# Selective-scan mixer with gated residual and ternary-weight quantised MLP

A Trainium2 kernel in raw Bass, and a series of changes to it. Each change is traced through the code, then its result is given.

The first `nc.Block()` projects, convolves and activates four batches, stores `u` and the scan's B and C rows to DRAM scratch, and quantises three MLP weight matrices into `wq`. The second block runs 32 scan steps per batch (four quarters of eight). In step k = 32b + 8q + s the scalar engine fills `dA[s % 2]`, the vector engine or Pool fills `dBu[s % 2]`, the vector engine scans into `hh[s % 2]`, Pool multiplies by `cc`, and the tensor engine adds the product into `banks[d]`. The MLP of the previous batch runs interleaved with these steps. Explicit semaphores and the per-turn counters of `Line` order the engines: `s_scan` counts scans, `s_sum` counts tensor-engine sums, and `s_exp`, `s_m1v`, `s_m1p` and `s_m2` count the other stages.

## The inputs

The reference program's inputs, by name, type and shape:

~~~text
x: float32 [4, 512, 512]
ctx_1024: float32 [4, 512, 256]
g_xattn: float32 [1]
g_ffn: float32 [1]
L0_xattn_in_proj_w: float32 [512, 256]
L0_xattn_conv_w: float32 [512, 1, 4]
L0_xattn_conv_b: float32 [512]
L0_xattn_x_proj_w: float32 [48, 512]
L0_xattn_dt_proj_w: float32 [512, 16]
L0_xattn_dt_proj_b: float32 [512]
L0_xattn_A_log: float32 [512, 16]
L0_xattn_D: float32 [512]
L0_ffn_w1: float32 [2048, 512]
L0_ffn_w2: float32 [2048, 512]
L0_ffn_w3: float32 [512, 2048]
~~~

## The kernel

This version passes the check below.

~~~python
from contextlib import ExitStack
import concourse.bass as bass
from concourse import mybir
from concourse.alu_op_type import AluOpType as ALU
ACT = mybir.ActivationFunctionType
AX = mybir.AxisListType
F32 = mybir.dt.float32
BF16 = mybir.dt.bfloat16
U8 = mybir.dt.uint8
P = 128
NB, L, DM = 4, 512, 512
DC = 256
NS, RANK = 16, 16
NE = DM // P
KC = DC // P
FF = 2048
KF = FF // P
NCH = FF // 512
TAPS = 4
WCOLS = DM * FF // P
GN = 2
STEPS = 8
GROUPS = NS // GN
MAGIC = 12582912.0
SMALL_E = 0.015625
POOL_M1 = (1, 3, 5, 7)
class Line:
    def __init__(self, sem, book, name):
        self.sem, self.marks, self.per = sem, book.setdefault(name, {}), book.get(name + " per turn", 1)
        self.book, self.name = book, name
        self.base = self.n = 0
    def turn(self, index):
        self.base, self.n = index * self.per, 0
        return self
    def did(self, ins, mark=None):
        ins.then_inc(self.sem, 1)
        self.n += 1
        if mark is not None:
            self.marks[mark] = self.n
        self.book[self.name + " per turn"] = max(self.n, self.book.get(self.name + " per turn", 0))
    def own(self, eng):
        eng.wait_ge(self.sem, self.base + self.n)
    def need(self, eng, mark, index):
        eng.wait_ge(self.sem, index * self.per + self.marks.get(mark, 1))
def build(nc, book, x, ctx_t, in_w, xp_w, dt_w, weights, consts, out):
    u_dram = nc.dram_tensor("u_scratch", [NB, P, NE, L], F32).ap()
    bc_dram = nc.dram_tensor("bc_scratch", [NB, 2 * NS, L], F32).ap()
    with ExitStack() as ctx:
        def sb(name, shape, dt=F32):
            return ctx.enter_context(nc.sbuf_tensor(name, shape, dt))
        def sem(name):
            return ctx.enter_context(nc.semaphore(name))
        def line(name):
            return Line(sem("s_" + name), book, name)
        wq = sb("wq", [P, 3, WCOLS], BF16)
        dt_all = sb("dt_all", [P, NB, NE, L])
        du_all = sb("du_all", [P, NB, NE, L])
        arena = sb("arena", [P, 22528])
        cst = sb("cst", [P, 96])
        ident = sb("ident", [P, P])
        ident_b = sb("ident_b", [P, P], BF16)
        diag_d = sb("diag_d", [P, NE, P])
        sm = sb("sm", [P, 256])
        banks = [ctx.enter_context(nc.psum_tensor(f"bank{i}", [P, 512], F32)) for i in range(8)]
        def view(at, *shape):
            n = 1
            for m in shape:
                n *= m
            v = arena[:, at:at + n]
            if len(shape) == 2:
                v = v.rearrange("p (a b) -> p a b", a=shape[0])
            if len(shape) == 3:
                v = v.rearrange("p (a b c) -> p a b c", a=shape[0], b=shape[1])
            return v
        dA = [view(0, GN, L), view(1024, GN, L)]
        dBu = [view(2048, GN, L), view(3072, GN, L)]
        hh = [view(4096, GN, L), view(5120, GN, L)]
        bb = [view(6144, GN, L), view(7168, GN, L)]
        cc = [view(8192, GN, L), view(9216, GN, L)]
        x2 = view(10240, NE, L)
        xin = view(12288, NE, L)
        ubuf = view(14336, NE, L)
        hbuf = view(16384, NCH, 512)
        th = [view(18432, 512), view(18944, 512)]
        hq = view(19456, 1024).bitcast(BF16)
        hqT = view(20480, 1024).bitcast(BF16).rearrange("p (a b) -> p a b", a=KF)
        xq = view(21504, 256).bitcast(BF16)
        xqT = view(21760, 256).bitcast(BF16).rearrange("p (a b) -> p a b", a=NE)
        xc = view(22016, 512)
        raw = view(0, WCOLS)
        ctx_sb = view(8192, KC, L)
        ipw = view(9216, KC, DM)
        ee = view(10240, NE, L)
        ln = view(14336, NE, L)
        poly = view(16384, NE, L)
        mask = view(18432, 512).bitcast(U8).rearrange("p (a b) -> p a b", a=NE)
        xpad = [view(18944, 516), view(19460, 516)]
        acc = [view(19976, 512), view(20488, 512)]
        xd = view(21000, 512)
        dtw = view(21512, DM)
        xpw = view(22024, NE, RANK + 2 * NS)
        cw = cst[:, 0:16].rearrange("p (e k) -> p e k", e=NE)
        cb, dtb, dskip = cst[:, 16:20], cst[:, 20:24], cst[:, 24:28]
        a_neg = cst[:, 28:92].rearrange("p (e n) -> p e n", e=NE)
        gates = cst[:, 92:94]
        col = iter(range(256))
        def small(n=1):
            a = next(col)
            for _ in range(n - 1):
                next(col)
            return sm[:, a:a + n]
        one, magic, nhalf = small(), small(), small(16)
        wsum, wabs, wmean, winv = small(8), small(), small(3), small()
        bn6 = small(24).rearrange("p (a b) -> p a b", a=4)
        mv4 = small(8).rearrange("p (a b) -> p a b", a=4)
        xmv = small(32).rearrange("p (a b) -> p a b", a=16)
        rstd, zbias, rstd_h, zbias_h = small(16), small(16), small(16), small(16)
        gx_h, m1d, m2d, g3d = small(), small(), small(), small()
        st6, mv, am, v1, cfac, amx, ri, cs, sa, sbv, sah, kk, k2 = (
            small(6), small(2), small(), small(), small(), small(), small(), small(), small(), small(),
            small(), small(), small())
        amh, ssq, am1, ss1, v2, rh, amhx, csh, fin = (
            small(4), small(4), small(), small(), small(), small(), small(), small(), small(2))
        ones = diag_d[:, 0, :]
        d_cst, d_ctx, d_w, d_x = sem("d_cst"), sem("d_ctx"), sem("d_w"), sem("d_x")
        d_bw, d_uw = sem("d_bw"), sem("d_uw")
        d_b = [sem("d_b0"), sem("d_b1")]
        d_c = [sem("d_c0"), sem("d_c1")]
        d_u, d_xin, d_out = sem("d_u"), sem("d_xin"), sem("d_out")
        s_prep, s_prep_a, s_id, s_du, s_xst = (
            sem("s_prep"), sem("s_prep_a"), sem("s_id"), sem("s_du"), sem("s_xst"))
        FV, FA, FP, FG = line("front_vector"), line("front_scalar"), line("front_tensor"), line("front_pool")
        WV, WA, WP = line("weight_vector"), line("weight_scalar"), line("weight_tensor")
        s_exp, s_m1v, s_m1p, s_scan, s_m2, s_sum, s_seed = (
            sem("s_exp"), sem("s_m1v"), sem("s_m1p"), sem("s_scan"), sem("s_m2"), sem("s_sum"), sem("s_seed"))
        YV, YA, YP = line("gate_vector"), line("gate_scalar"), line("gate_tensor")
        MV, MA, MP, MG = line("mlp_vector"), line("mlp_scalar"), line("mlp_tensor"), line("mlp_pool")
        s_fin = sem("s_fin")
        s_gone = sem("s_gone")
        def plain(eng):
            eng.sem_inc(s_gone, 1)
        def front_tensor(pe, b):
            FP.turn(b)
            pe.wait_ge(d_ctx, 16 * (b + 1))
            for e in range(NE):
                if e >= 2:
                    FA.need(pe, f"ev{e - 2}", b)
                for k in range(KC):
                    mm = pe.matmul(banks[e % 2][:, :], ipw[:, k, e * P:(e + 1) * P], ctx_sb[:, k, :],
                                   start=(k == 0), stop=(k == KC - 1))
                FP.did(mm, f"in{e}")
            for e in range(NE):
                FV.need(pe, f"u{e}", b)
                mm = pe.matmul(banks[2][0:RANK + 2 * NS, :], xpw[:, e, :], du_all[:, b, e, :],
                               start=(e == 0), stop=(e == NE - 1))
            FP.did(mm, "xp")
            FA.need(pe, "xd", b)
            for e in range(NE):
                FP.did(pe.matmul(banks[3 + e][:, :], dtw[0:RANK, e * P:(e + 1) * P], xd[0:RANK, :],
                                 start=True, stop=True), f"dt{e}")
        def front_scalar_a(act, b):
            FA.turn(b)
            def evac(e):
                FP.need(act, f"in{e}", b)
                if e >= 2:
                    FV.need(act, f"u{e - 2}", b)
                act.activation(xpad[e % 2][:, 3:3 + L], banks[e % 2][:, :], ACT.Copy)
                FA.did(act.activation(acc[e % 2], banks[e % 2][:, :], ACT.Identity,
                                      bias=cb[:, e:e + 1], scale=cw[:, e, 3:4]), f"ev{e}")
            def tanh(e):
                FV.need(act, f"conv{e}", b)
                FA.did(act.activation(banks[3 + e][:, :], acc[e % 2], ACT.Tanh), f"th{e}")
            evac(0)
            evac(1)
            tanh(0)
            evac(2)
            tanh(1)
            evac(3)
            tanh(2)
            tanh(3)
            FP.need(act, "xp", b)
            act.wait_ge(d_bw, 16 * (b + 1))
            FA.did(act.activation(xd[0:RANK + 2 * NS, :], banks[2][0:RANK + 2 * NS, :], ACT.Copy), "xd")
        def front_scalar_b(act, b):
            for e in range(NE):
                FP.need(act, f"dt{e}", b)
                act.activation(ee[:, e, :], banks[3 + e][:, :], ACT.Abs, bias=dtb[:, e:e + 1])
                FA.did(act.activation(dt_all[:, b, e, :], banks[3 + e][:, :], ACT.Relu,
                                      bias=dtb[:, e:e + 1]), f"relu{e}")
            FA.own(act)
            FA.did(act.activation(ee, ee, ACT.Exp, scale=-1.0), "ee")
            FA.own(act)
            FA.did(act.activation(ln, ee, ACT.Ln, bias=one, scale=1.0), "ln")
        def front_vector_a(v, b):
            FV.turn(b)
            def conv(e):
                FA.need(v, f"ev{e}", b)
                for k in (2, 1, 0):
                    if k < 2:
                        FV.own(v)
                    FV.did(v.scalar_tensor_tensor(out=acc[e % 2], in0=xpad[e % 2][:, k:k + L],
                                                  scalar=cw[:, e, k:k + 1], in1=acc[e % 2],
                                                  op0=ALU.mult, op1=ALU.add), f"conv{e}")
            def silu(e):
                FA.need(v, f"th{e}", b)
                FV.did(v.scalar_tensor_tensor(out=du_all[:, b, e, :], in0=banks[3 + e][:, :], scalar=1.0,
                                              in1=acc[e % 2], op0=ALU.add, op1=ALU.mult), f"u{e}")
            conv(0)
            conv(1)
            silu(0)
            conv(2)
            silu(1)
            conv(3)
            silu(2)
            silu(3)
            v.wait_ge(d_x, 16 * (b + 1))
            for e in range(NE):
                FV.did(v.bn_stats(bn6[:, e, :], xin[:, e, :]))
            FV.own(v)
            plain(v)
            for e in range(NE):
                FV.did(v.bn_aggr(mv4[:, e, :], bn6[:, e, :]))
            FV.own(v)
            v.tensor_copy(xmv[:, bass.ds(4 * b, 4), :], mv4).then_inc(s_xst, 1)
        def front_vector_b(v, b):
            FA.need(v, "ee", b)
            FV.did(v.tensor_scalar(mask, ee, SMALL_E, None, ALU.is_lt))
            FA.need(v, "ln", b)
            FG.need(v, "poly", b)
            FV.own(v)
            plain(v)
            FV.did(v.copy_predicated(ln, mask, poly))
            FV.own(v)
            FV.did(v.tensor_tensor(dt_all[:, b, :, :], dt_all[:, b, :, :], ln, ALU.add), "dt")
        def front_pool(g, b):
            FG.turn(b)
            FA.need(g, "ee", b)
            plain(g)
            FG.did(g.tensor_scalar(poly, ee, 1.0 / 3.0, -0.5, ALU.mult, ALU.add))
            FG.own(g)
            FG.did(g.tensor_tensor(poly, poly, ee, ALU.mult))
            FG.own(g)
            plain(g)
            FG.did(g.tensor_scalar(poly, poly, 1.0, 1.0, ALU.mult, ALU.add))
            FG.own(g)
            FG.did(g.tensor_tensor(poly, poly, ee, ALU.mult), "poly")
            FV.need(g, "dt", b)
            g.wait_ge(d_uw, 16 * (b + 1))
            plain(g)
            g.tensor_tensor(du_all[:, b, :, :], du_all[:, b, :, :], dt_all[:, b, :, :], ALU.mult).then_inc(s_du, 1)
        WC = WCOLS // 8
        def weight_scalar_sum(act, w):
            WA.turn(w)
            act.wait_ge(d_w, 16 * (w + 1))
            for c in range(8):
                WA.did(act.activation(wq[:, w, c * WC:(c + 1) * WC], raw[:, c * WC:(c + 1) * WC], ACT.Abs,
                                      accum_out=wsum[:, c:c + 1]), "sum")
        def weight_tensor(pe, w):
            WP.turn(w)
            WA.need(pe, "sum", w)
            WP.did(pe.matmul(banks[7][:, 0:8], ones, wsum, start=True, stop=True), "total")
        def weight_vector_mean(v, w):
            WV.turn(w)
            WP.need(v, "total", w)
            WV.did(v.reduce_sum(wabs, banks[7][:, 0:8], AX.X))
            WV.own(v)
            WV.did(v.tensor_scalar(wabs, wabs, 1.0 / (DM * FF), 1e-5, ALU.mult, ALU.max))
            WV.own(v)
            WV.did(v.tensor_copy(wmean[:, bass.ds(w, 1)], wabs))
            WV.did(v.reciprocal(winv, wabs), "inv")
        def weight_scalar_round(act, w):
            WV.need(act, "inv", w)
            for c in range(4):
                s = slice(c * 2 * WC, (c + 1) * 2 * WC)
                WA.did(act.activation(raw[:, s], raw[:, s], ACT.Identity, bias=magic, scale=winv), f"r{c}")
        def weight_vector_clip(v, w):
            for c in range(4):
                s = slice(c * 2 * WC, (c + 1) * 2 * WC)
                WA.need(v, f"r{c}", w)
                WV.did(v.tensor_scalar(raw[:, s], raw[:, s], MAGIC + 1.0, MAGIC - 1.0, ALU.min, ALU.max))
                WV.own(v)
                WV.did(v.tensor_scalar(wq[:, w, s], raw[:, s], MAGIC, None, ALU.subtract), "quant")
        with nc.Block() as block:
            @block.sync
            def _(sp):
                sp.sem_inc(d_bw, 16)
                sp.dma_start(cst[:, 0:94], consts).then_inc(d_cst, 16)
                sp.dma_start(ctx_sb, ctx_t[0]).then_inc(d_ctx, 16)
                sp.dma_start(ipw, in_w).then_inc(d_cst, 16)
                sp.dma_start(xpw, xp_w).then_inc(d_cst, 16)
                sp.dma_start(dtw[0:RANK, :], dt_w).then_inc(d_cst, 16)
                sp.dma_start(xin, x[0].rearrange("(e p) f -> p e f", p=P)).then_inc(d_x, 16)
                sp.dma_start(raw, weights[0]).then_inc(d_w, 16)
                def scratch(b):
                    FV.need(sp, "u3", b)
                    sp.wait_ge(s_du, b + 1)
                    sp.dma_start(u_dram[b], du_all[:, b, :, :]).then_inc(d_uw, 16)
                    FA.need(sp, "xd", b)
                    sp.dma_start(bc_dram[b], xd[RANK:RANK + 2 * NS, :]).then_inc(d_bw, 16)
                def turn(b):
                    FP.need(sp, "in3", b)
                    sp.dma_start(ctx_sb, ctx_t[b + 1]).then_inc(d_ctx, 16)
                    scratch(b)
                    sp.wait_ge(s_xst, b + 1)
                    sp.dma_start(xin, x[b + 1].rearrange("(e p) f -> p e f", p=P)).then_inc(d_x, 16)
                with sp.Fori(0, 2) as b:
                    turn(b)
                    WV.need(sp, "quant", b)
                    sp.dma_start(raw, weights[b + 1]).then_inc(d_w, 16)
                turn(2)
                scratch(3)
                sp.wait_ge(d_uw, 16 * NB)
                sp.wait_ge(d_bw, 16 * (NB + 1))
            @block.gpsimd
            def _(g):
                g.memset(ident[:, :], 0.0).then_inc(s_id, 1)
                g.sem_inc(s_du, 1)
                g.wait_ge(s_id, 1)
                g.affine_select(out=ident[:, :], in_=ident[:, :], compare_op=ALU.not_equal, fill=1.0,
                                base=0, pattern=[[-1, P]], channel_multiplier=1).then_inc(s_id, 1)
                with g.Fori(0, NB) as b:
                    front_pool(g, b)
                g.wait_ge(s_xst, NB + 1)
                g.tensor_tensor(rstd, rstd_h, nhalf, ALU.pow).then_inc(s_id, 1)
                g.wait_ge(s_id, 3)
            @block.scalar
            def _(act):
                act.wait_ge(s_prep, 2)
                act.activation(a_neg, a_neg, ACT.Exp).then_inc(s_prep_a, 1)
                act.activation(gates, gates, ACT.Tanh).then_inc(s_prep_a, 1)
                with act.Fori(0, 3) as b:
                    front_scalar_a(act, b)
                    weight_scalar_sum(act, b)
                    weight_scalar_round(act, b)
                    front_scalar_b(act, b)
                front_scalar_a(act, 3)
                front_scalar_b(act, 3)
            @block.tensor
            def _(pe):
                pe.wait_ge(d_cst, 64)
                pe.wait_ge(s_prep, 2)
                with pe.Fori(0, 3) as b:
                    front_tensor(pe, b)
                    weight_tensor(pe, b)
                front_tensor(pe, 3)
            @block.vector
            def _(v):
                v.memset(one, 1.0)
                v.memset(magic, MAGIC)
                v.memset(nhalf, -0.5)
                v.memset(ones, 1.0)
                v.memset(xpad[0][:, 0:3], 0.0)
                v.memset(xpad[1][:, 0:3], 0.0).then_inc(s_prep, 1)
                v.wait_ge(d_cst, 64)
                v.tensor_scalar(cst[:, 0:20], cst[:, 0:20], 0.5, None, ALU.mult).then_inc(s_prep, 1)
                v.wait_ge(s_prep, 2)
                with v.Fori(0, 3) as b:
                    front_vector_a(v, b)
                    weight_vector_mean(v, b)
                    weight_vector_clip(v, b)
                    front_vector_b(v, b)
                front_vector_a(v, 3)
                v.wait_ge(s_xst, NB)
                v.tensor_scalar(rstd_h, xmv[:, :, 1], 1e-5, None, ALU.add).then_inc(s_xst, 1)
                front_vector_b(v, 3)
                v.wait_ge(s_prep_a, 2)
                v.tensor_scalar(a_neg, a_neg, -1.0, None, ALU.mult)
                v.tensor_scalar(gx_h, gates[:, 0:1], 0.5, None, ALU.mult)
                v.tensor_scalar(m1d, wmean[:, 0:1], 1.0 / 127.0, None, ALU.mult)
                v.tensor_scalar(m2d, wmean[:, 1:2], 1.0 / 127.0, None, ALU.mult)
                v.scalar_tensor_tensor(out=g3d, in0=wmean[:, 2:3], scalar=1.0 / 127.0, in1=gates[:, 1:2],
                                       op0=ALU.mult, op1=ALU.mult)
                v.wait_ge(s_id, 2)
                v.tensor_copy(ident_b[:, :], ident[:, :])
                for e in range(NE):
                    v.tensor_scalar(diag_d[:, e, :], ident[:, :], dskip[:, e:e + 1], None, ALU.mult)
                v.wait_ge(s_id, 3)
                v.scalar_tensor_tensor(out=zbias, in0=xmv[:, :, 0], scalar=-1.0, in1=rstd,
                                       op0=ALU.mult, op1=ALU.mult).then_inc(s_prep, 1)
                v.wait_ge(s_prep, 3)
                v.tensor_scalar(rstd_h, rstd, 0.5, None, ALU.mult)
                v.tensor_scalar(zbias_h, zbias, 0.5, None, ALU.mult).then_inc(s_prep, 1)
                v.wait_ge(s_prep, 4)
                v.memset(dA[0][:, :, 0:1], 0.0)
                v.memset(dA[1][:, :, 0:1], 0.0).then_inc(s_prep, 1)
                v.wait_ge(s_prep, 5)
        def m1(eng, b, q, s, s_done):
            k, d = 32 * b + 8 * q + s, s % NE
            eng.wait_ge(d_b[s // NE], 16 * (4 * b + q + 1))
            plain(eng)
            ins = eng.tensor_tensor(dBu[s % 2], du_all[:, b, d, :].unsqueeze(1).to_broadcast([P, GN, L]),
                                    bb[s // NE], ALU.mult)
            ins.then_inc(s_done, 1)
        N_POOL, N_VEC = len(POOL_M1), STEPS - len(POOL_M1)
        def step_vector(v, b, q, s):
            k = 32 * b + 8 * q + s
            if s not in POOL_M1:
                v.wait_ge(s_scan, k + 1)
                m1(v, b, q, s, s_m1v)
                done = N_VEC * (4 * b + q) + len([i for i in range(s + 1) if i not in POOL_M1])
                v.wait_ge(s_m1v, done)
            else:
                v.wait_ge(s_m1p, N_POOL * (4 * b + q) + len([i for i in POOL_M1 if i <= s]))
            v.wait_ge(s_exp, k + 1)
            v.wait_ge(s_sum, k + 1)
            v.tensor_tensor_scan(hh[s % 2].rearrange("p a b -> p (a b)"), dA[s % 2].rearrange("p a b -> p (a b)"),
                                 dBu[s % 2].rearrange("p a b -> p (a b)"), 0.0, ALU.mult, ALU.add).then_inc(s_scan, 1)
        def step_pool(g, b, q, s):
            k = 32 * b + 8 * q + s
            if s + 1 in POOL_M1:
                g.wait_ge(s_scan, k + 2)
                m1(g, b, q, s + 1, s_m1p)
            g.wait_ge(s_scan, k + 3)
            g.wait_ge(d_c[s // NE], 16 * (4 * b + q + 1))
            g.tensor_tensor(hh[s % 2], hh[s % 2], cc[s // NE], ALU.mult).then_inc(s_m2, 1)
        def step_tensor(pe, b, q, s):
            k, d = 32 * b + 8 * q + s, s % NE
            pe.wait_ge(s_m2, k + 1)
            for j in range(GN):
                mm = pe.matmul(banks[d][:, :], ident[:, :], hh[s % 2][:, j, :], start=False, stop=False,
                               skip_group_check=True)
            mm.then_inc(s_sum, 1)
        def exps(act, b, q, s):
            k, d = 32 * b + 8 * q + s, s % NE
            act.wait_ge(s_scan, k + 1)
            for j in range(GN):
                n = q * 2 * GN + (s // NE) * GN + j
                ins = act.activation(dA[s % 2][:, j, 1:L], dt_all[:, b, d, 1:L], ACT.Exp,
                                     scale=a_neg[:, d, bass.ds(n, 1)])
            ins.then_inc(s_exp, 1)
        def seed_tensor(pe, b):
            pe.wait_ge(d_u, 16 * (b + 1))
            for d in range(NE):
                mm = pe.matmul(banks[d][:, :], diag_d[:, d, :], ubuf[:, d, :], start=True, stop=False,
                               skip_group_check=True)
            mm.then_inc(s_seed, 1)
        def gate_scalar(act, b):
            YA.turn(b)
            act.wait_ge(s_seed, b + 1)
            act.wait_ge(d_xin, 16 * (b + 1))
            for d in range(NE):
                act.activation(hbuf[:, d, :], xin[:, d, :], ACT.Identity,
                               bias=zbias[:, bass.ds(4 * b + d, 1)], scale=rstd[:, bass.ds(4 * b + d, 1)])
                YA.did(act.activation(ubuf[:, d, :], xin[:, d, :], ACT.Tanh,
                                      bias=zbias_h[:, bass.ds(4 * b + d, 1)],
                                      scale=rstd_h[:, bass.ds(4 * b + d, 1)]), f"z{d}")
        def gate_vector(v, b):
            YV.turn(b)
            for d in range(NE):
                YA.need(v, f"z{d}", b)
                YV.did(v.scalar_tensor_tensor(out=ubuf[:, d, :], in0=ubuf[:, d, :], scalar=1.0,
                                              in1=hbuf[:, d, :], op0=ALU.add, op1=ALU.mult), f"sz{d}")
            for d in range(NE):
                v.wait_ge(s_sum, 32 * b + 32 - NE + d + 3)
                if d == 0:
                    YV.own(v)
                YV.did(v.tensor_tensor(hbuf[:, d, :], banks[d][:, :], ubuf[:, d, :], ALU.mult), f"g{d}")
            for t in range(NE):
                YP.need(v, f"t{t}", b)
                YV.did(v.scalar_tensor_tensor(out=x2[:, t, :], in0=banks[6 + t % 2][:, :], scalar=gx_h,
                                              in1=xin[:, t, :], op0=ALU.mult, op1=ALU.add), f"x{t}")
        def gate_tensor(pe, b):
            YP.turn(b)
            YV.need(pe, "g3", b)
            for t in range(NE):
                if t >= 2:
                    YV.need(pe, f"x{t - 2}", b)
                for d in range(NE):
                    mm = pe.transpose(banks[6 + t % 2][:, d * P:(d + 1) * P],
                                      hbuf[:, d, t * P:(t + 1) * P], ident[:, :])
                YP.did(mm, f"t{t}")
        bankA, bankB, bankT, bankO = banks[4], banks[5], banks[6][:, :].bitcast(BF16), banks[7]
        w1q = wq[:, 0, :].rearrange("p (k n) -> p k n", k=NE)
        w2q = wq[:, 1, :].rearrange("p (k n) -> p k n", k=NE)
        w3q = wq[:, 2, :].rearrange("p (k n) -> p k n", k=KF)
        def mlp_vector(v, i, q, s):
            def did(ins, mark=None):
                MV.did(ins, mark)
                MV.own(v)
            if s == 0:
                MV.turn(i)
                did(v.bn_stats(st6, x2[:, q, :]))
                plain(v)
                did(v.bn_aggr(mv, st6))
                MV.did(v.tensor_scalar(v1, mv[:, 1:2], 1.0 + 1e-6, 1e-11, ALU.mult, ALU.add), "v1")
                did(v.tensor_scalar(xc, x2[:, q, :], mv[:, 0:1], None, ALU.subtract))
                did(v.tensor_reduce(am, xc, AX.X, ALU.max, apply_absolute_value=True))
            if s == 1:
                MG.need(v, "cfac", i)
                did(v.tensor_scalar(amx, am, cfac, 1e-5, ALU.mult, ALU.max))
                did(v.reciprocal(ri, amx))
                did(v.tensor_scalar(cs, ri, cfac, 127.0, ALU.mult, ALU.mult))
                did(v.tensor_scalar(xc, xc, cs, MAGIC, ALU.mult, ALU.add))
                MV.did(v.tensor_scalar(xq, xc, MAGIC, None, ALU.subtract), "xq")
                MV.did(v.tensor_scalar(sa, amx, m1d, None, ALU.mult))
                did(v.tensor_scalar(sbv, amx, m2d, None, ALU.mult))
                MV.did(v.tensor_scalar(sah, sa, 0.5, None, ALU.mult), "sah")
                did(v.tensor_scalar(kk, sa, sbv, 0.5, ALU.mult, ALU.mult))
                MV.did(v.tensor_scalar(k2, kk, kk, None, ALU.mult))
            if 2 <= s < 2 + NCH:
                c = s - 2
                MA.need(v, f"th{c}", i)
                did(v.scalar_tensor_tensor(out=th[c % 2], in0=th[c % 2], scalar=1.0, in1=bankA[:, :],
                                           op0=ALU.add, op1=ALU.mult))
                did(v.tensor_tensor(hbuf[:, c, :], th[c % 2], bankB[:, :], ALU.mult), f"h{c}")
                MV.did(v.tensor_reduce(amh[:, c:c + 1], hbuf[:, c, :], AX.X, ALU.max, apply_absolute_value=True))
            if s == 6:
                MV.own(v)
                did(v.tensor_reduce(am1, amh, AX.X, ALU.max))
                MA.need(v, f"sq{NCH - 1}", i)
                did(v.tensor_reduce(ss1, ssq, AX.X, ALU.add))
                did(v.tensor_scalar(ss1, ss1, k2, 1.0 / FF, ALU.mult, ALU.mult))
                MV.did(v.tensor_scalar(v2, ss1, 1e-6, None, ALU.add), "v2")
            if s == 7:
                MG.need(v, "rh", i)
                did(v.tensor_scalar(rh, rh, kk, None, ALU.mult))
                did(v.tensor_scalar(amhx, am1, rh, 1e-5, ALU.mult, ALU.max))
                did(v.reciprocal(ri, amhx))
                did(v.tensor_scalar(csh, ri, rh, 127.0, ALU.mult, ALU.mult))
                did(v.tensor_scalar(fin[:, 0:1], amhx, g3d, None, ALU.mult))
                hall = hbuf.rearrange("p a b -> p (a b)")
                did(v.tensor_scalar(hall, hall, csh, MAGIC, ALU.mult, ALU.add))
                MV.did(v.tensor_scalar(hq, hall, MAGIC, None, ALU.subtract), "hq")
        def mlp_last(v, i, q):
            MP.need(v, "o", i)
            v.scalar_tensor_tensor(out=x2[:, q, :], in0=bankO[:, :], scalar=fin[:, 0:1], in1=x2[:, q, :],
                                   op0=ALU.mult, op1=ALU.add).then_inc(s_fin, 1)
        def mlp_pool(g, i, s):
            if s == 0:
                MG.turn(i)
                MV.need(g, "v1", i)
                MG.did(g.tensor_tensor(cfac, v1, nhalf[:, 0:1], ALU.pow), "cfac")
            if s == 6:
                MV.need(g, "v2", i)
                MG.did(g.tensor_tensor(rh, v2, nhalf[:, 0:1], ALU.pow), "rh")
        def mlp_scalar(act, i, s):
            if s == 1:
                MA.turn(i)
                MP.need(act, "xT", i)
                MA.did(act.activation(xqT.rearrange("p a b -> p (a b)"), bankT[:, 0:512], ACT.Copy), "xqT")
            if 2 <= s < 2 + NCH:
                c = s - 2
                if c == 0:
                    MV.need(act, "sah", i)
                if c >= 2:
                    MV.need(act, f"h{c - 2}", i)
                MP.need(act, f"ab{c}", i)
                MA.did(act.activation(th[c % 2], bankA[:, :], ACT.Tanh, scale=sah), f"th{c}")
            if 3 <= s < 3 + NCH:
                c = s - 3
                MV.need(act, f"h{c}", i)
                MA.did(act.activation(hq[:, c * 512:(c + 1) * 512], hbuf[:, c, :], ACT.Square,
                                      accum_out=ssq[:, c:c + 1]), f"sq{c}")
            if s == 7:
                for half in range(2):
                    MP.need(act, f"hT{half}", i)
                    MA.did(act.activation(hqT[:, 8 * half:8 * half + 8, :].rearrange("p a b -> p (a b)"), bankT,
                                          ACT.Copy), f"hqT{half}")
        def mlp_tensor(pe, i, s):
            if s == 1:
                MP.turn(i)
                MV.need(pe, "xq", i)
                for k in range(NE):
                    mm = pe.transpose(bankT[:, k * P:(k + 1) * P], xq[:, k * P:(k + 1) * P], ident_b[:, :])
                MP.did(mm, "xT")
            if 2 <= s < 2 + NCH:
                c = s - 2
                if c == 0:
                    MA.need(pe, "xqT", i)
                else:
                    MV.need(pe, f"h{c - 1}", i)
                for bank, w in ((bankA, w1q), (bankB, w2q)):
                    for k in range(NE):
                        mm = pe.matmul(bank[:, :], xqT[:, k, :], w[:, k, c * 512:(c + 1) * 512],
                                       start=(k == 0), stop=(k == NE - 1))
                MP.did(mm, f"ab{c}")
            if s == 7:
                MV.need(pe, "hq", i)
                for half in range(2):
                    if half:
                        MA.need(pe, "hqT0", i)
                    for k in range(8):
                        f = 8 * half + k
                        mm = pe.transpose(bankT[:, k * P:(k + 1) * P], hq[:, f * P:(f + 1) * P], ident_b[:, :])
                    MP.did(mm, f"hT{half}")
                MA.need(pe, "hqT1", i)
                for f in range(KF):
                    mm = pe.matmul(bankO[:, :], hqT[:, f, :], w3q[:, f, :], start=(f == 0), stop=(f == KF - 1))
                MP.did(mm, "o")
        def quarter_scalar(act, b, q, scan, mlp):
            for s in range(STEPS):
                if scan:
                    exps(act, b, q, s)
                if mlp:
                    mlp_scalar(act, 4 * b + q - 4, s)
        def quarter_vector(v, b, q, scan, mlp, last):
            for s in range(STEPS):
                if scan:
                    step_vector(v, b, q, s)
                if s == 0 and last:
                    mlp_last(v, 4 * b + q - 5, q - 1)
                if mlp:
                    mlp_vector(v, 4 * b + q - 4, q, s)
        def quarter_pool(g, b, q, scan, mlp):
            for s in range(STEPS):
                if mlp:
                    mlp_pool(g, 4 * b + q - 4, s)
                if scan:
                    step_pool(g, b, q, s)
        def quarter_tensor(pe, b, q, scan, mlp):
            for s in range(STEPS):
                if mlp:
                    mlp_tensor(pe, 4 * b + q - 4, s)
                if scan:
                    step_tensor(pe, b, q, s)
        def store(sp, b, q):
            sp.wait_ge(s_fin, 4 * b + q + 1)
            sp.dma_start(out[b].rearrange("(e p) f -> e p f", p=P)[q], x2[:, q, :]).then_inc(d_out, 16)
        def load_states(sp, b, q):
            for half in range(2):
                sp.wait_ge(s_m2, 32 * b + 8 * q + NE * half - NE)
                n = q * 2 * GN + half * GN
                for dst, row, done in ((bb[half], 0, d_b[half]), (cc[half], NS, d_c[half])):
                    sp.dma_start(dst, bc_dram[b, bass.ds(row + n, GN), :].unsqueeze(0).to_broadcast([P, GN, L]))\
                        .then_inc(done, 16)
        with nc.Block() as block:
            @block.sync
            def _(sp):
                def load_states_first():
                    for half in range(2):
                        for dst, row, done in ((bb[half], 0, d_b[half]), (cc[half], NS, d_c[half])):
                            n = row + half * GN
                            sp.dma_start(dst, bc_dram[0, n:n + GN, :].unsqueeze(0).to_broadcast([P, GN, L]))\
                                .then_inc(done, 16)
                sp.dma_start(ubuf, u_dram[0]).then_inc(d_u, 16)
                load_states_first()
                sp.dma_start(xin, x[0].rearrange("(e p) f -> p e f", p=P)).then_inc(d_xin, 16)
                with sp.Fori(1, NE) as q:
                    load_states(sp, 0, q)
                with sp.Fori(1, NB) as b:
                    load_states(sp, b, 0)
                    YV.need(sp, "x3", b - 1)
                    sp.dma_start(ubuf, u_dram[b]).then_inc(d_u, 16)
                    sp.dma_start(xin, x[b].rearrange("(e p) f -> p e f", p=P)).then_inc(d_xin, 16)
                    with sp.Fori(1, NE) as q:
                        load_states(sp, b, q)
                        store(sp, b - 1, q - 1)
                    store(sp, b - 1, NE - 1)
                with sp.Fori(0, NE) as q:
                    store(sp, NB - 1, q)
                sp.wait_ge(d_out, 16 * NB * NE)
            @block.scalar
            def _(act):
                with act.Fori(0, NE) as q:
                    quarter_scalar(act, 0, q, True, False)
                gate_scalar(act, 0)
                with act.Fori(1, NB) as b:
                    with act.Fori(0, NE) as q:
                        quarter_scalar(act, b, q, True, True)
                    gate_scalar(act, b)
                with act.Fori(0, NE) as q:
                    quarter_scalar(act, NB, q, False, True)
            @block.vector
            def _(v):
                v.sem_inc(s_scan, 2)
                with v.Fori(0, NE) as q:
                    quarter_vector(v, 0, q, True, False, False)
                gate_vector(v, 0)
                with v.Fori(1, NB) as b:
                    quarter_vector(v, b, 0, True, True, False)
                    with v.Fori(1, NE) as q:
                        quarter_vector(v, b, q, True, True, True)
                    mlp_last(v, 4 * b - 1, NE - 1)
                    v.wait_ge(d_out, 16 * 4 * b)
                    gate_vector(v, b)
                quarter_vector(v, NB, 0, False, True, False)
                with v.Fori(1, NE) as q:
                    quarter_vector(v, NB, q, False, True, True)
                mlp_last(v, NB * NE - 1, NE - 1)
            @block.gpsimd
            def _(g):
                with g.Fori(0, NE) as q:
                    quarter_pool(g, 0, q, True, False)
                with g.Fori(1, NB) as b:
                    with g.Fori(0, NE) as q:
                        quarter_pool(g, b, q, True, True)
                with g.Fori(0, NE) as q:
                    quarter_pool(g, NB, q, False, True)
            @block.tensor
            def _(pe):
                seed_tensor(pe, 0)
                pe.sem_inc(s_sum, 2)
                with pe.Fori(0, NE) as q:
                    quarter_tensor(pe, 0, q, True, False)
                gate_tensor(pe, 0)
                with pe.Fori(1, NB) as b:
                    seed_tensor(pe, b)
                    with pe.Fori(0, NE) as q:
                        quarter_tensor(pe, b, q, True, True)
                    gate_tensor(pe, b)
                with pe.Fori(0, NE) as q:
                    quarter_tensor(pe, NB, q, False, True)
def kernel(**inputs):
    import numpy as np
    import concourse.bacc as bacc
    from concourse.bass_utils import run_bass_kernel_spmd
    def blocks(a, n):
        return np.ascontiguousarray(a.reshape(n, P, -1).transpose(1, 0, 2).reshape(P, -1))
    g = {k: np.asarray(v) for k, v in inputs.items()}
    arrays = {
        "x": np.ascontiguousarray(g["x"]),
        "ctx_t": np.stack([blocks(g["ctx_1024"][b].T, KC) for b in range(NB)]).reshape(NB, P, KC, L),
        "in_w": blocks(g["L0_xattn_in_proj_w"].T, KC).reshape(P, KC, DM),
        "xp_w": blocks(g["L0_xattn_x_proj_w"].T, NE).reshape(P, NE, RANK + 2 * NS),
        "dt_w": np.ascontiguousarray(g["L0_xattn_dt_proj_w"].T),
        "weights": np.stack([blocks(g["L0_ffn_w1"].T, NE), blocks(g["L0_ffn_w2"].T, NE),
                             blocks(g["L0_ffn_w3"].T, KF)]),
        "consts": np.concatenate([
            blocks(g["L0_xattn_conv_w"].reshape(DM, TAPS), NE), blocks(g["L0_xattn_conv_b"], NE),
            blocks(g["L0_xattn_dt_proj_b"], NE), blocks(g["L0_xattn_D"], NE),
            blocks(g["L0_xattn_A_log"], NE),
            np.broadcast_to(g["g_xattn"].reshape(1, 1), (P, 1)),
            np.broadcast_to(g["g_ffn"].reshape(1, 1), (P, 1))], axis=1),
    }
    book = {}
    for _ in range(2):
        nc = bacc.Bacc("TRN2", target_bir_lowering=False, num_devices=1)
        args = [nc.dram_tensor(n, list(a.shape), F32, kind="ExternalInput").ap() for n, a in arrays.items()]
        out = nc.dram_tensor("out", [NB, L, DM], F32, kind="ExternalOutput").ap()
        build(nc, book, *args, out)
    r = run_bass_kernel_spmd(nc, [arrays], core_ids=[0])
    return r.results[0]["out"]
~~~

## The check

Each version is built for the chip and then run in the instruction-level simulator with its race detector on. The run must end, and the outputs must be finite and agree with the reference within bounds. A version can fail by a data race (a PSUM bank conflict among them), a semaphore race, a deadlock, NaN or inf, wrong values, a read of memory that it has not written, or a refusal by the build. The simulator fills memory that was never written with NaN and refuses most reads of bytes that still belong to an earlier tile.

## Change 1, to the kernel above

~~~diff
--- before.py
+++ after.py
@@ -179,7 +179,7 @@
             tanh(2)
             tanh(3)
             FP.need(act, "xp", b)
-            act.wait_ge(d_bw, 16 * (b + 1))
+            act.wait_ge(d_bw, 16 * b)
             FA.did(act.activation(xd[0:RANK + 2 * NS, :], banks[2][0:RANK + 2 * NS, :], ACT.Copy), "xd")
         def front_scalar_b(act, b):
             for e in range(NE):
@@ -283,7 +283,6 @@
         with nc.Block() as block:
             @block.sync
             def _(sp):
-                sp.sem_inc(d_bw, 16)
                 sp.dma_start(cst[:, 0:94], consts).then_inc(d_cst, 16)
                 sp.dma_start(ctx_sb, ctx_t[0]).then_inc(d_ctx, 16)
                 sp.dma_start(ipw, in_w).then_inc(d_cst, 16)
@@ -293,7 +292,7 @@
                 sp.dma_start(raw, weights[0]).then_inc(d_w, 16)
                 def scratch(b):
                     FV.need(sp, "u3", b)
-                    sp.wait_ge(s_du, b + 1)
+                    sp.wait_ge(s_du, b)
                     sp.dma_start(u_dram[b], du_all[:, b, :, :]).then_inc(d_uw, 16)
                     FA.need(sp, "xd", b)
                     sp.dma_start(bc_dram[b], xd[RANK:RANK + 2 * NS, :]).then_inc(d_bw, 16)
@@ -310,11 +309,10 @@
                 turn(2)
                 scratch(3)
                 sp.wait_ge(d_uw, 16 * NB)
-                sp.wait_ge(d_bw, 16 * (NB + 1))
+                sp.wait_ge(d_bw, 16 * NB)
             @block.gpsimd
             def _(g):
                 g.memset(ident[:, :], 0.0).then_inc(s_id, 1)
-                g.sem_inc(s_du, 1)
                 g.wait_ge(s_id, 1)
                 g.affine_select(out=ident[:, :], in_=ident[:, :], compare_op=ALU.not_equal, fill=1.0,
                                 base=0, pattern=[[-1, P]], channel_multiplier=1).then_inc(s_id, 1)
@@ -395,22 +393,22 @@
         def step_vector(v, b, q, s):
             k = 32 * b + 8 * q + s
             if s not in POOL_M1:
-                v.wait_ge(s_scan, k + 1)
+                v.wait_ge(s_scan, k)
                 m1(v, b, q, s, s_m1v)
                 done = N_VEC * (4 * b + q) + len([i for i in range(s + 1) if i not in POOL_M1])
                 v.wait_ge(s_m1v, done)
             else:
                 v.wait_ge(s_m1p, N_POOL * (4 * b + q) + len([i for i in POOL_M1 if i <= s]))
             v.wait_ge(s_exp, k + 1)
-            v.wait_ge(s_sum, k + 1)
+            v.wait_ge(s_sum, k)
             v.tensor_tensor_scan(hh[s % 2].rearrange("p a b -> p (a b)"), dA[s % 2].rearrange("p a b -> p (a b)"),
                                  dBu[s % 2].rearrange("p a b -> p (a b)"), 0.0, ALU.mult, ALU.add).then_inc(s_scan, 1)
         def step_pool(g, b, q, s):
             k = 32 * b + 8 * q + s
             if s + 1 in POOL_M1:
-                g.wait_ge(s_scan, k + 2)
+                g.wait_ge(s_scan, k + 1)
                 m1(g, b, q, s + 1, s_m1p)
-            g.wait_ge(s_scan, k + 3)
+            g.wait_ge(s_scan, k + 2)
             g.wait_ge(d_c[s // NE], 16 * (4 * b + q + 1))
             g.tensor_tensor(hh[s % 2], hh[s % 2], cc[s // NE], ALU.mult).then_inc(s_m2, 1)
         def step_tensor(pe, b, q, s):
@@ -451,7 +449,7 @@
                 YV.did(v.scalar_tensor_tensor(out=ubuf[:, d, :], in0=ubuf[:, d, :], scalar=1.0,
                                               in1=hbuf[:, d, :], op0=ALU.add, op1=ALU.mult), f"sz{d}")
             for d in range(NE):
-                v.wait_ge(s_sum, 32 * b + 32 - NE + d + 3)
+                v.wait_ge(s_sum, 32 * b + 32 - NE + d + 2)
                 if d == 0:
                     YV.own(v)
                 YV.did(v.tensor_tensor(hbuf[:, d, :], banks[d][:, :], ubuf[:, d, :], ALU.mult), f"g{d}")
@@ -662,7 +660,7 @@
                     quarter_scalar(act, NB, q, False, True)
             @block.vector
             def _(v):
-                v.sem_inc(s_scan, 2)
+                v.memset(fin[:, 1:2], 0.0).then_inc(s_scan, 1)
                 with v.Fori(0, NE) as q:
                     quarter_vector(v, 0, q, True, False, False)
                 gate_vector(v, 0)
@@ -689,7 +687,7 @@
             @block.tensor
             def _(pe):
                 seed_tensor(pe, 0)
-                pe.sem_inc(s_sum, 2)
+                pe.nop().then_inc(s_sum, 1)
                 with pe.Fori(0, NE) as q:
                     quarter_tensor(pe, 0, q, True, False)
                 gate_tensor(pe, 0)
~~~

The change removes the head-start increments on `d_bw` and `s_du`, starts `s_scan` and `s_sum` at 1 through a `memset` and a `nop`, and lowers most matching thresholds by one step. Two things are to be checked: whether every `s_scan` and `s_sum` wait, including the unedited one in `exps`, is reachable and protects its buffer, and whether the `d_bw` wait still protects `xd` from overwriting.

`s_scan` holds 1 from the `memset` plus one per scan, and `s_sum` holds 1 from the `nop` plus one per `step_tensor`. In `step_vector` a wait for k means k - 1 scans or sums, through step k - 2, the last reader of `dBu[s % 2]` and `hh[s % 2]`. In `step_pool`, k + 1 covers scan k - 1 before the next `m1`, and k + 2 covers scan k. The gate's 32b + 30 + d means 32b + 29 + d sums, ending with the last sum into `banks[d]`. The unedited `act.wait_ge(s_scan, k + 1)` needs scan k - 1, which waits for `s_exp` at k, `s_sum` at k - 1 and its own `m1`, and so for nothing of step k. It is reachable, and it covers the earlier reader of `dA[s % 2]`.

`d_bw` gains 16 per `bc_dram[b]` store, so `act.wait_ge(d_bw, 16 * b)` needs stores 0 to b - 1 before `xd` is rewritten. Store b is issued behind `FA.need(sp, "xd", b)`, so it cannot supply that count. Likewise `s_du` at b shows that Pool has passed its `d_uw` wait of batch b - 1 before store b adds to `d_uw`.

Verdict: it passes the check.

Result: the version passed the check.

## Change 2, on top of change 1

~~~diff
--- before.py
+++ after.py
@@ -393,7 +393,7 @@
         def step_vector(v, b, q, s):
             k = 32 * b + 8 * q + s
             if s not in POOL_M1:
-                v.wait_ge(s_scan, k)
+                v.wait_ge(s_scan, k + 1)
                 m1(v, b, q, s, s_m1v)
                 done = N_VEC * (4 * b + q) + len([i for i in range(s + 1) if i not in POOL_M1])
                 v.wait_ge(s_m1v, done)
@@ -420,7 +420,7 @@
             mm.then_inc(s_sum, 1)
         def exps(act, b, q, s):
             k, d = 32 * b + 8 * q + s, s % NE
-            act.wait_ge(s_scan, k + 1)
+            act.wait_ge(s_scan, k)
             for j in range(GN):
                 n = q * 2 * GN + (s // NE) * GN + j
                 ins = act.activation(dA[s % 2][:, j, 1:L], dt_all[:, b, d, 1:L], ACT.Exp,
~~~

The change raises the `s_scan` threshold before the vector engine's `m1` in `step_vector` from `k` to `k + 1`, and lowers the one in `exps` from `k + 1` to `k`. Two things are to be checked: whether the vector engine's own earlier instructions can always bring `s_scan` to `k + 1`, and whether `s_scan` at `k` means that `dA[s % 2]` is free for `exps`.

The raised wait runs only for s = 0, 2, 4 and 6. A value of k + 1 is the `memset` increment plus scans 0 to k - 1, and all of these stand earlier in the vector engine's own program; at k = 0 the `memset` alone meets it. Scan k - 1 needs `s_m1p` from Pool's `m1`, `s_exp` at k and `s_sum` at k - 1. Pool's `m1` there waits for `s_scan` at k - 1, `exps` at k - 1 waits for the same value, and of the scans the sum needs only those up to scan k - 3. None of them needs step k, so no circle forms, and scan k - 2 has also finished with `dBu[s % 2]`.

In `exps`, `s_scan` at k contains at most one increment that is not a scan, hence at least k - 1 scans. Scan k waits for `s_exp` at k + 1, so it cannot be one of them. VectorE's queue is strict FIFO, so the finished scans include k - 2, the last reader of `dA[s % 2]`. Scan k - 1 may still run, but it reads the other slot. For k = 0 and 1 the slot that `exps` writes has no earlier scan.

Verdict: it passes the check.

Result: the version passed the check.

## Change 3, on top of change 2

~~~diff
--- before.py
+++ after.py
@@ -393,7 +393,6 @@
         def step_vector(v, b, q, s):
             k = 32 * b + 8 * q + s
             if s not in POOL_M1:
-                v.wait_ge(s_scan, k + 1)
                 m1(v, b, q, s, s_m1v)
                 done = N_VEC * (4 * b + q) + len([i for i in range(s + 1) if i not in POOL_M1])
                 v.wait_ge(s_m1v, done)
~~~

The change deletes the `s_scan` wait that `step_vector` makes before the vector engine's own `m1`. Two things are to be checked: whether the scan two steps back is ordered before `m1` overwrites `dBu[s % 2]`, and whether the `memset` increment and successive scan increments of `s_scan` stay ordered, so that the counts awaited in `exps` and `step_pool` identify the intended scans.

For b = 0, q = 0 the vector program runs `m1` of step 0, scan 0, scan 1, then `m1` of step 2. Scan 0 reads `dBu[0]`, and the `m1` of step 2 writes `dBu[0]`. Between them the vector engine waits at s = 1 for `s_m1p` at 1, `s_exp` at 2 and `s_sum` at 1. Pool's `m1` and `exps` of step 1 were each released by `s_scan` at 1, which the `memset` alone supplies, and `s_sum` at 1 is the `nop`. At s = 2 it waits only for `d_b[0]` at 16, a load. The last vector completion it has waited for is `m1` of step 0, so the write races with scan 0's read.

The `s_scan` increments themselves all come from one strict FIFO queue, `memset` first, so the counts in `exps` and `step_pool` still name the intended scans. Scan 1 also stands between reader and writer, and the Trainium skill's VectorE page says one intervening vector op removed the same-engine staleness it measured. No page shows harm on the chip from this order; the race detector's ordering rule is what breaks.

Verdict: it fails with a data race.

Result: the version failed with a data race.

~~~text
RaceCondition: Single-core race (core 0)
WRITE(arena) without proper synchronization with prior op READ(arena) which is DVE instruction #174, but this WRITE is only synchronized with DVE instructions through #173.
Prior Instruction I-1680 : DVE TensorScalarPtr wait:S[s_sum]>=R[DVE_tmp_1674] out=[dt.float32@arena_set+4096:[[22528, 128], [1, 1024]]] in=[dt.float32@arena_set:[[22528, 128], [1, 1024]], 0, dt.float32@arena_set+2048:[[22528, 128], [1, 1024]]] op0=AluOpType.mult reverse0=False op1=AluOpType.add reverse1=False apply_transpose=False is_tensor_scalar_addr=False is_scalar_tensor_tensor=True is_tensor_tensor_scan=True negate_second_output=False  update:S[s_scan]++1
[cut]
~~~

## Change 4, on top of change 1

~~~diff
--- before.py
+++ after.py
@@ -420,7 +420,7 @@
             mm.then_inc(s_sum, 1)
         def exps(act, b, q, s):
             k, d = 32 * b + 8 * q + s, s % NE
-            act.wait_ge(s_scan, k + 1)
+            act.wait_ge(s_scan, k)
             for j in range(GN):
                 n = q * 2 * GN + (s // NE) * GN + j
                 ins = act.activation(dA[s % 2][:, j, 1:L], dt_all[:, b, d, 1:L], ACT.Exp,
~~~

The change lowers the `s_scan` threshold in `exps` from `k + 1` to `k`, leaving the waits in `step_vector` and `step_pool` as they are. Two things are to be checked: whether the scan two steps back has finished reading `dA[s % 2]` when `exps` writes it, and whether the `memset` increment of `s_scan` is ordered before the first scan's increment.

`exps` at step k rewrites columns 1 to 511 of `dA[s % 2]`, which scan k - 2 read last. `s_scan` holds one increment from the `memset` and one per scan, so a value of k contains at least k - 1 scans. Scan k cannot count, because `v.wait_ge(s_exp, k + 1)` holds it until this `exps` has run. The Trainium skill's PSUM page calls VectorE's queue strict FIFO, so the done scans include 0 to k - 2. At k = 2 the value 2 is the `memset` and scan 0: slot 0 is free while scan 1 may still read slot 1. At k = 0 and 1 no scan two steps back exists.

The `memset` on `fin[:, 1:2]` is the vector engine's first instruction of the second block. `m1` of step 0 follows it, and scan 0 stands behind `v.wait_ge(s_m1v, done)` with `done` equal to 1. The queue thus takes `s_scan` from 0 to 1 by the `memset` and from 1 to 2 by scan 0. The thresholds k in `step_vector` and k + 1, k + 2 in `step_pool` keep their meaning.

Verdict: it passes the check.

Result: the version passed the check.
